# A change to a kernel

A Trainium2 kernel in raw Bass. Each change is traced through the code before it is run; then its result is given, and at the end why.

## The inputs

From the reference program:

~~~python
kernel_name = 'mk_gnn_ffn_d4_gnn_r16_f6a6ba'
~~~

The reference program's inputs, by name, type and shape:

~~~text
x: float32 [3125, 256]
src: int32 [50000]
dst: int32 [50000]
edge_weight: float32 [50000]
L0_ffn_Wg: float32 [256, 8]
L0_ffn_bg: float32 [8]
L0_ffn_bias: float32 [8]
L0_ffn_W1: float32 [8, 256, 512]
L0_ffn_b1: float32 [8, 512]
L0_ffn_W2: float32 [8, 512, 256]
L0_ffn_b2: float32 [8, 256]
L1_gnn_W1: float32 [256, 256]
L1_gnn_att_src1: float32 [1, 4, 64]
L1_gnn_att_dst1: float32 [1, 4, 64]
L1_gnn_b1: float32 [256]
L1_gnn_W2: float32 [256, 256]
L1_gnn_att_src2: float32 [1, 4, 64]
L1_gnn_att_dst2: float32 [1, 4, 64]
L1_gnn_b2: float32 [256]
L1_ffn_router_w: float32 [8, 256]
L1_ffn_w1: float32 [8, 256, 256]
L1_ffn_b1: float32 [8, 256]
L1_ffn_w2: float32 [8, 256, 256]
L1_ffn_b2: float32 [8, 256]
L2_gnn_W: float32 [256, 256]
L2_gnn_b: float32 [256]
L2_gnn_W1: float32 [256, 256]
L2_gnn_b1: float32 [256]
L2_gnn_W2: float32 [256, 256]
L2_gnn_b2: float32 [256]
L2_ffn_W_gat: float32 [256, 16]
L2_ffn_att_src: float32 [4, 4]
L2_ffn_att_dst: float32 [4, 4]
L2_ffn_b_gat: float32 [16]
L2_ffn_ln_gamma: float32 [16]
L2_ffn_ln_beta: float32 [16]
L2_ffn_W1: float32 [4, 256, 512]
L2_ffn_b1: float32 [4, 512]
L2_ffn_W2: float32 [4, 512, 256]
L2_ffn_b2: float32 [4, 256]
L2_ffn_edge_index: int32 [2, 65536]
L3_gnn_W1_l: float32 [256, 256]
L3_gnn_b1: float32 [256]
L3_gnn_W1_r: float32 [256, 256]
L3_gnn_W2_l: float32 [256, 256]
L3_gnn_b2: float32 [256]
L3_gnn_W2_r: float32 [256, 256]
L3_ffn_Wg: float32 [256, 8]
L3_ffn_bg: float32 [8]
L3_ffn_W1: float32 [8, 256, 1024]
L3_ffn_b1: float32 [8, 1024]
L3_ffn_W2: float32 [8, 1024, 256]
L3_ffn_b2: float32 [8, 256]
~~~

## The kernel

This version passes the check below. Parts that the changes do not touch are left out, as marked.

~~~python
import concourse.bass as bass
from concourse import mybir
from contextlib import ExitStack
F32 = mybir.dt.float32
I32 = mybir.dt.int32
U32 = mybir.dt.uint32
ALU = mybir.AluOpType
ACT = mybir.ActivationFunctionType
AX = mybir.AxisListType.X
DVE = mybir.EngineType.DVE
PE = mybir.EngineType.PE
RMAX = bass.bass_isa.ReduceOp.max
P = 128
N = 3125
D = 256
KD = D // P
NT = -(-N // P)
NPAD = NT * P
LAST = N - (NT - 1) * P
TG = 5
NG = NT // TG
HEADS = 4
LN_EPS = 1e-5
SLOPE = 0.2
EG = 4
GB = 4
AHEAD = GB - 1
U = EG * GB
CHUNK = 400
NCH = NPAD // CHUNK
GUARD = 60.0
SC = 8
class Edges:
    def __init__(self, name, count, parts, drops):
        self.name, self.parts, self.cols = name, parts, count // parts
        self.tiles = -(-(count // P + NT) // U) * U
        self.slots = P * self.tiles
        self.rows = self.slots + (count if drops else 0)
        self.drops = drops
def program(nc, a, out):
    LA = Edges("by_src", 50000, 125, False)
    LB = Edges("by_dst", 50000, 125, False)
    LF = Edges("by_ffn_dst", 65536, 128, True)
    TMAX = LF.tiles
    whole = ExitStack()
    with whole:
        scopes = [0]
        spent = []
        def scope(ctx):
# ... lines 50 to 55 left out
            def sb(name, shape, dt=F32):
                return ctx.enter_context(nc.sbuf_tensor(f"{name}_{n}", shape, dt))
            def pb(name, shape, dt=F32):
                return ctx.enter_context(nc.psum_tensor(f"{name}_{n}", shape, dt))
            def sem(name):
                s = nc.alloc_semaphore(f"{name}_{n}")
                ctx.callback(spent.append, s)
                return s
# ... lines 64 to 66 left out
        def hold(eng, sem, value):
            eng.wait_ge(sem, value)
            eng.sem_inc(passed, 1)
        def linker(eng, sem, base=0):
            at = [0]
            def link(ins):
                at[0] += 1
                ins.then_inc(sem, 1)
                if isinstance(base, int):
                    eng.wait_ge(sem, base + at[0])
                else:
                    hold(eng, sem, base + at[0])
            return link
        X = sb("X", [P, NT, D])
        ident = sb("ident", [P, P])
        iota_row = sb("iota_row", [P, P])
        before = sb("before", [P, P])
        ones = sb("ones", [P, P])
        eps = sb("eps", [P, 1])
        DINV = sb("DINV", [P, NT])
        list_dram = {e.name: nc.dram_tensor(f"list_{e.name}", [e.rows, 4], F32, kind="Internal").ap()
# ... lines 88 to 90 left out
        WGAT = D + HEADS
        WF = 16 + HEADS
        tab1 = [nc.dram_tensor(f"table_ones{i}", [NPAD, W1TAB], F32, kind="Internal").ap() for i in range(3)]
        tabg = [nc.dram_tensor(f"table_gat{i}", [NPAD, WGAT], F32, kind="Internal").ap() for i in range(2)]
        tabx = nc.dram_tensor("table_gcn", [NPAD, D], F32, kind="Internal").ap()
        tabf = nc.dram_tensor("table_ffn_gat", [NPAD, WF], F32, kind="Internal").ap()
# ... lines 97 to 103 left out
        def setup():
            with ExitStack() as ctx:
                sb, pb, sem = scope(ctx)
                C = LF.cols
# ... lines 108 to 138 left out
                with nc.Block() as block:
                    @block.sync
                    def _(sp):
                        def load(e, src, dst):
                            sp.dma_start(dst[0:e.parts, :], src.rearrange("(p c) -> p c", c=e.cols)).then_inc(loaded, 16)
# ... lines 144 to 176 left out
                    def _(dve):
# ... lines 178 to 185 left out
                        for n, e in enumerate((LA, LB, LF)):
# ... lines 187 to 205 left out
                            PER = 5
                            with dve.Fori(0, NT) as b:
                                at = [0]
                                def inner(ins, base=b * PER, at=at, n=n):
                                    at[0] += 1
                                    ins.then_inc(ranks[n], 1)
                                    dve.wait_ge(ranks[n], base + at[0])
# ... lines 213 to 230 left out
                                def inner2(ins, base=b * 3, at=at2, n=n):
                                    at[0] += 1
                                    ins.then_inc(bases[n], 1)
                                    dve.wait_ge(bases[n], base + at[0])
# ... lines 235 to 255 left out
                    def _(pe):
                        pe.wait_ge(made, 5)
                        for n, e in enumerate((LA, LB, LF)):
                            pe.wait_ge(totals, n + 1)
                            nc.tensor.matmul(pre[:, :], before[0:e.parts, :], tot[0:e.parts, :], start=True, stop=True)
                            nc.tensor.matmul(cnt[:, :], ones[0:e.parts, :], tot[0:e.parts, :], start=True, stop=True).then_inc(prefixed, 1)
# ... lines 262 to 264 left out
            def turn(h, first, n):
                nc.gpsimd.tensor_copy(stage[0:q, h, :, :], rec[e.name][0:q, bass.ds(first, SC), :]).then_inc(staged, 1)
                nc.gpsimd.tensor_copy(sti[0:q, h, :], adr[e.name][0:q, bass.ds(first, SC)]).then_inc(staged, 1)
                hold(pool, staged, n * 2 + 2)
                for c in range(SC):
                    pool.indirect_dma_start(list_dram[e.name], bass.IndirectOffsetOnAxis(sti[0:q, h, c:c + 1], 0),
                                            stage[0:q, h, c, :], None).then_inc(landed[h], 16)
# ... lines 272 to 285 left out
        def row_broadcast(v):
            return v.partition_broadcast(P)
        def ln_stats(dve, link, waits, i, st, mv, var_ready, rstd_ready, rstd):
            for j in range(TG):
                nc.vector.bn_stats(st[:, j, :], X[:, bass.ds(i * TG + j, 1), :].rearrange("p a d -> p (a d)")).then_inc(link, 1)
            hold(dve, link, i * (2 * TG) + TG)
            for j in range(TG):
                nc.vector.bn_aggr(mv[:, j, :], st[:, j, :]).then_inc(link, 1)
            hold(dve, link, i * (2 * TG) + 2 * TG)
            nc.vector.engine_nop().then_inc(var_ready, 1)
            hold(dve, rstd_ready, i + 1)
# ... lines 297 to 316 left out
                    psG = pb("psG", [P, TG, 8])
                if AD is not None:
                    sbc = sb("sbc", [P, width, c])
                    dbc = sb("dbc", [P, width, c])
                    tmp = sb("tmp", [P, 2, TG, width, c])
                    amax = sb("amax", [P, 64])
                    gmax = sb("gmax", [P, HEADS])
                    zt = sb("zt", [P, NT, HEADS])
                    ut = sb("ut", [P, NT, HEADS])
                loaded, stats, var_ready, sd_ready = sem("loaded"), sem("stats"), sem("var_ready"), sem("sd_ready")
                xs_ready, turned_s, turned_c, done = sem("xs_ready"), sem("turned_s"), sem("turned_c"), sem("done")
                mult, kept, chain, stored = sem("mult"), sem("kept"), sem("chain"), sem("stored")
                xtc, att, red, whole_s, gm = sem("xtc"), sem("att"), sem("red"), sem("whole_s"), sem("gm")
                nloads = 0
                loads = []
                if W is not None:
                    loads.append((Wsb[:, :, :], W.rearrange("(k p) n -> p k n", p=P)))
                if logits is not None:
                    loads += [(Wgs[:, k, 0:E], wg_view[:, k, :]) for k in range(KD)]
                    loads += [(bgb[:, n, :], row_broadcast(v)) for n, v in enumerate(bgs)]
                if AD is not None:
                    loads.append((sbc[:, :, :].rearrange("p h c -> p (h c)"), row_broadcast(attS)))
                    loads.append((dbc[:, :, :].rearrange("p h c -> p (h c)"), row_broadcast(attD)))
                with nc.Block() as block:
                    @block.sync
                    def _(sp):
                        for dst, s_ in loads:
                            sp.dma_start(dst, s_, allow_slow_non_contiguous=True).then_inc(loaded, 16)
                        if loads:
                            sp.wait_ge(loaded, 16 * len(loads))
                        if table is not None:
                            sp.wait_ge(whole_s, 1)
                            sp.dma_start(table.rearrange("(t p) w -> p t w", p=P), (TB if raw is None else raw)[:, :, :]).then_inc(stored, 16)
                            sp.wait_ge(stored, 16)
                    @block.scalar
                    def _(act):
                        if loads:
                            act.wait_ge(loaded, 16 * len(loads))
                        with act.Fori(0, NG) as i:
                            if ln:
                                act.wait_ge(var_ready, i + 1)
                                nc.scalar.activation(sd[:, :], mv[:, :, 1], ACT.Sqrt, bias=eps[:, 0:1]).then_inc(sd_ready, 1)
                            if turned:
                                act.wait_ge(turned_s, i * TG + TG)
                                for j in range(TG):
                                    nc.scalar.copy(xts[:, j, :, :].rearrange("p k n -> p (k n)"), psT[:, j // 2, j % 2, :]).then_inc(turned_c, 1)
                            if XT is not None:
                                for j in range(TG):
                                    nc.scalar.copy(XT[:, :, bass.ds((i * TG + j) * P, P)],
                                                   psT[:, j // 2, j % 2, :].rearrange("p (k n) -> p k n", k=KD)).then_inc(xtc, 1)
                            if W is not None:
                                act.wait_ge(mult, i * TG + TG)
                                for j in range(TG):
                                    nc.scalar.activation(TB[:, bass.ds(i * TG + j, 1), 0:nout].rearrange("p a d -> p (a d)"),
                                                         psL[:, j // 2, j % 2, 0:nout], ACT.Copy,
                                                         scale=1.0 if scale is None else scale[:, bass.ds(i * TG + j, 1)]).then_inc(kept, 1)
                    @block.gpsimd
                    def _(pool):
                        if AD is not None:
                            pool.wait_ge(gm, 1)
                            nc.gpsimd.partition_all_reduce(gmax[:, :], amax[:, 0:HEADS], P, RMAX).then_inc(gm, 1)
                    @block.tensor
                    def _(pe):
                        if turned:
                            if loads:
                                pe.wait_ge(loaded, 16 * len(loads))
                            with pe.Fori(0, NG) as i:
                                pe.wait_ge(xs_ready, i + 1)
                                for j in range(TG):
                                    for k in range(KD):
                                        m = nc.tensor.transpose(psT[:, j // 2, j % 2, k * P:(k + 1) * P], xs[:, j, k * P:(k + 1) * P], ident[:, :])
                                    m.then_inc(turned_s, 1)
                                for j in range(TG):
                                    pe.wait_ge(turned_c, i * TG + j + 1)
                                    if W is not None:
                                        for k in range(KD):
                                            m = nc.tensor.matmul(psL[:, j // 2, j % 2, 0:nout], xts[:, j, k, :], Wsb[:, k, :],
                                                                 start=(k == 0), stop=(k == KD - 1))
                                        m.then_inc(mult, 1)
                                    if logits is not None:
                                        for k in range(KD):
                                            m = nc.tensor.matmul(psG[:, j, 0:E], xts[:, j, k, :], Wgs[:, k, 0:E],
                                                                 start=(k == 0), stop=(k == KD - 1))
                                        m.then_inc(att, 1)
                    @block.vector
                    def _(dve):
                        if loads:
                            dve.wait_ge(loaded, 16 * len(loads))
                        if ones_col is not None:
                            nc.vector.memset((TB if raw is None else raw)[:, :, ones_col:ones_col + 1], 1.0).then_inc(done, 1)
                        else:
                            dve.sem_inc(done, 1)
                        with dve.Fori(0, NG) as i:
                            hold(dve, done, i + 1)
                            if ln:
                                ln_stats(dve, stats, None, i, st, mv, var_ready, sd_ready, rstd)
                                nc.vector.reciprocal(rstd[:, :], sd[:, :]).then_inc(chain, 1)
                                hold(dve, chain, i + 1)
                            for j in range(TG):
                                t = bass.ds(i * TG + j, 1)
                                dst = xs[:, j, :] if turned else TB[:, t, 0:D].rearrange("p a d -> p (a d)")
                                if ln:
                                    m = nc.vector.tensor_scalar(dst, X[:, t, :].rearrange("p a d -> p (a d)"), mv[:, j, 0:1],
                                                                rstd[:, j:j + 1], ALU.subtract, ALU.mult)
                                else:
                                    m = nc.vector.tensor_copy(dst, src[:, t, 0:D].rearrange("p a d -> p (a d)"))
                            m.then_inc(xs_ready, 1)
                            if raw is not None:
                                hold(dve, xs_ready, i + 1)
                                nc.vector.tensor_copy(raw[:, bass.ds(i * TG, TG), 0:D], xs[:, :, :]).then_inc(red, 1)
                                hold(dve, red, i + 1)
                            if resid:
                                hold(dve, xs_ready, i + 1)
                                xg = X[:, bass.ds(i * TG, TG), :]
                                nc.vector.tensor_tensor(xg, xg, xs[:, :, :], ALU.add).then_inc(red, 1)
                                hold(dve, red, i + 1)
                            if logits is not None:
                                hold(dve, att, (i + 1) * TG)
                                lg = LG[:, bass.ds(i * TG, TG), 0:E]
                                nb = len(bgs)
                                for n in range(max(nb, 1)):
                                    if nb == 0:
                                        nc.vector.tensor_copy(lg, psG[:, :, 0:E]).then_inc(whole_s, 1)
                                    else:
                                        in0 = psG[:, :, 0:E] if n == 0 else lg
                                        nc.vector.tensor_tensor(lg, in0, bgb[:, n:n + 1, :].to_broadcast([P, TG, E]), ALU.add).then_inc(whole_s, 1)
                                        hold(dve, whole_s, i * nb + n + 1)
                            if XT is not None:
                                hold(dve, xtc, (i + 1) * TG)
                            if W is not None:
                                hold(dve, kept, (i + 1) * TG)
                            if AD is not None:
                                h5 = TB[:, bass.ds(i * TG, TG), 0:width * c].rearrange("p t (h c) -> p t h c", h=width)
                                nc.vector.tensor_tensor(tmp[:, 0, :, :, :], h5, sbc[:, :, :].unsqueeze(1).to_broadcast([P, TG, width, c]), ALU.mult)
                                nc.vector.tensor_tensor(tmp[:, 1, :, :, :], h5, dbc[:, :, :].unsqueeze(1).to_broadcast([P, TG, width, c]), ALU.mult).then_inc(att, 1)
                                hold(dve, att, i + 1)
                                nc.vector.tensor_reduce(TB[:, bass.ds(i * TG, TG), width * c:width * c + width], tmp[:, 0, :, :, :], AX, ALU.add)
                                nc.vector.tensor_reduce(AD[:, bass.ds(i * TG, TG), 0:width], tmp[:, 1, :, :, :], AX, ALU.add).then_inc(red, 1)
                                hold(dve, red, i + 1)
                            nc.vector.engine_nop().then_inc(done, 1)
                        if AD is not None:
                            base = NG
                            As = TB[:, :, width * c:width * c + width]
                            link = linker(dve, red, base=NG)
                            nc.vector.tensor_reduce(amax[:, 0:HEADS], As.rearrange("p t h -> p h t"), AX, ALU.max).then_inc(gm, 1)
                            dve.wait_ge(gm, 2)
                            link(nc.vector.tensor_tensor(zt[:, :, :], AD[:, :, 0:HEADS], gmax[:, :].unsqueeze(1).to_broadcast([P, NT, HEADS]), ALU.add))
                            link(nc.vector.scalar_tensor_tensor(out=ut[:, :, :], in0=zt[:, :, :], scalar=SLOPE, in1=zt[:, :, :], op0=ALU.mult, op1=ALU.max))
                            link(nc.vector.tensor_tensor(zt[:, :, :], AD[:, :, 0:HEADS], As, ALU.add))
                            link(nc.vector.scalar_tensor_tensor(out=zt[:, :, :], in0=zt[:, :, :], scalar=SLOPE, in1=zt[:, :, :], op0=ALU.mult, op1=ALU.max))
                            link(nc.vector.scalar_tensor_tensor(out=AD[:, :, HEADS:2 * HEADS], in0=zt[:, :, :], scalar=GUARD, in1=ut[:, :, :], op0=ALU.add, op1=ALU.min))
                        if table is not None:
                            dve.wait_ge(done, NG + 1)
                            nc.vector.engine_nop().then_inc(whole_s, 1)
        def edge_sum(name, e, table, W, acc, AD=None, c=64):
            with ExitStack() as ctx:
                sb, pb, sem = scope(ctx)
                R = sb("R", [P, e.tiles + AHEAD * EG, 4])
                ids = sb("ids", [P, GB, EG], I32)
                G = sb("G", [P, GB, EG, W])
                S = sb("S", [P, GB, EG, P])
                psM = pb("psM", [P, EG, 512])
                if AD is not None:
                    St = sb("St", [P, GB, EG, P])
                    z = sb("z", [P, EG, HEADS])
                    psS = pb("psS", [P, 2, 512])
                    psE = pb("psE", [P, 2, 64, 2 * HEADS])
                loaded, ids_ready, s_ready = sem("loaded"), sem("ids_ready"), sem("s_ready")
                gathered = [sem(f"gathered{g}") for g in range(GB)]
                summed, added, cleared = sem("summed"), sem("added"), sem("cleared")
                turned_s, turned_c, fetched, scored, powered, weighed = (sem("turned_s"), sem("turned_c"), sem("fetched"),
                                                                       sem("scored"), sem("powered"), sem("weighed"))
                z_step = sem("z_step")
                trips = e.tiles // U
                FREE = (GB - 1) * EG
                on_act = 3 if AD is not None and c == 64 else 0
                shares = (on_act > 0) + (on_act < EG)
                with nc.Block() as block:
                    @block.sync
                    def _(sp):
                        sp.dma_start(R[:, 0:e.tiles, :], list_dram[e.name][0:e.slots, :].rearrange("(p t) r -> p t r", p=P)).then_inc(loaded, 16)
                        sp.wait_ge(loaded, 16)
                    @block.scalar
                    def _(act):
                        def take_ids(i, k0):
                            if i is None:
                                act.wait_ge(summed, k0 * EG + EG)
                                src = R[:, k0 * EG:k0 * EG + EG, 0]
                            else:
                                act.wait_ge(summed, i * U + (k0 * EG + EG))
                                src = R[:, bass.ds(i * U + k0 * EG, EG), 0]
                            nc.scalar.copy(ids[:, k0 % GB, :], src).then_inc(ids_ready, 1)
                        def keep_turned(i, k0):
                            act.wait_ge(turned_s, k0 + 1 if i is None else i * GB + (k0 + 1))
                            nc.scalar.copy(St[:, k0 % GB, :, :].rearrange("p j n -> p (j n)"), psS[:, k0 % 2, :]).then_inc(turned_c, 1)
                        def weigh_rows(g):
                            for j in range(on_act):
                                for h in range(HEADS):
                                    part = G[:, g, j, h * c:(h + 1) * c]
                                    m = nc.scalar.activation(part, part, ACT.Copy, scale=G[:, g, j, HEADS * c + h:HEADS * c + h + 1])
                            m.then_inc(weighed, 1)
                        act.wait_ge(loaded, 16)
                        act.wait_ge(cleared, 1)
                        for k in range(AHEAD):
                            take_ids(None, k)
                        if AD is not None:
                            keep_turned(None, 0)
                            keep_turned(None, 1)
                            act.wait_ge(scored, 1)
                            nc.scalar.activation(G[:, 0, :, HEADS * c:HEADS * c + HEADS], z[:, :, :], ACT.Exp).then_inc(powered, 1)
                            if on_act:
                                act.wait_ge(powered, 1)
                                weigh_rows(0)
                        with act.Fori(0, trips) as i:
                            for g in range(GB):
                                take_ids(i, g + AHEAD)
                                if AD is not None:
                                    keep_turned(i, g + 2)
                                    act.wait_ge(scored, i * GB + (g + 2))
                                    nc.scalar.activation(G[:, (g + 1) % GB, :, HEADS * c:HEADS * c + HEADS], z[:, :, :], ACT.Exp).then_inc(powered, 1)
                                    if on_act:
                                        act.wait_ge(powered, i * GB + (g + 2))
                                        weigh_rows((g + 1) % GB)
                    @block.gpsimd
                    def _(pool):
                        def gather(g):
                            for j in range(EG):
                                pool.indirect_dma_start(G[:, g, j, :], None, table,
                                                        bass.IndirectOffsetOnAxis(ids[:, g, j:j + 1], 0)).then_inc(gathered[g], 16)
                        with pool.Fori(0, trips) as i:
                            for g in range(GB):
                                hold(pool, ids_ready, i * GB + (g + 1))
                                gather(g)
                        if AD is not None:
                            pool.wait_ge(ids_ready, trips * GB + 1)
                            gather(0)
                    @block.tensor
                    def _(pe):
                        def turn(i, k0):
                            g = k0 % GB
                            hold(pe, s_ready, k0 + 1 if i is None else i * GB + (k0 + 1))
                            for j in range(EG):
                                m = nc.tensor.transpose(psS[:, k0 % 2, j * P:(j + 1) * P], S[:, g, j, :], ident[:, :])
                            m.then_inc(turned_s, 1)
                        def fetch(i, k0, bl):
                            g = k0 % GB
                            pe.wait_ge(turned_c, k0 + 1 if i is None else i * GB + (k0 + 1))
                            for j in range(EG):
                                m = nc.tensor.matmul(psE[:, k0 % 2, j, :], St[:, g, j, :],
                                                     AD[:, bass.ds(bl[j], 1), :].rearrange("p a h -> p (a h)"), start=True, stop=True)
                            m.then_inc(fetched, 1)
                        pe.sem_inc(summed, FREE)
                        pe.wait_ge(cleared, 1)
                        for j in range(EG):
                            nc.tensor.matmul(psM[:, j, 0:W], S[:, GB - 1, j, :], G[:, GB - 1, j, :], start=True, stop=True).then_inc(summed, 1)
                        if AD is not None:
                            _, bl = nc.values_load_multi_w_load_instructions(
                                blk[e.name][0:1, EG:3 * EG], engines=[PE], min_val=0, max_val=NT - 1,
                                skip_runtime_bounds_check_because="the chip clamps the block to the last one")
                            for k in range(2):
                                turn(None, k)
                                fetch(None, k, bl[k * EG:(k + 1) * EG])
                        with pe.Fori(0, trips) as i:
                            if AD is not None:
                                _, bl = nc.values_load_multi_w_load_instructions(
                                    blk[e.name][0:1, bass.ds(i * U + 3 * EG, U)], engines=[PE], min_val=0, max_val=NT - 1,
                                    skip_runtime_bounds_check_because="the chip clamps the block to the last one")
                            for g in range(GB):
                                if AD is not None:
                                    turn(i, g + 2)
                                    pe.wait_ge(weighed, (i * GB + (g + 1)) * shares)
                                else:
                                    pe.wait_ge(s_ready, i * GB + (g + 1))
                                    pe.wait_ge(gathered[g], i * (16 * EG) + 16 * EG)
                                for j in range(EG):
                                    pe.wait_ge(added, i * U + (g * EG + j + 1 + EG))
                                    nc.tensor.matmul(psM[:, j, 0:W], S[:, g, j, :], G[:, g, j, :], start=True, stop=True).then_inc(summed, 1)
                                if AD is not None:
                                    fetch(i, g + 2, bl[g * EG:(g + 1) * EG])
                    @block.vector
                    def _(dve):
                        def make_s(i, k0, j):
                            t = slice(k0 * EG + j, k0 * EG + j + 1) if i is None else bass.ds(i * U + (k0 * EG + j), 1)
                            m = nc.vector.tensor_scalar(S[:, k0 % GB, j, :], iota_row[:, :], R[:, t, 1:2].rearrange("p a r -> p (a r)"),
                                                        R[:, t, 2:3].rearrange("p a r -> p (a r)"), ALU.is_equal, ALU.mult)
                            if j == EG - 1:
                                m.then_inc(s_ready, 1)
                        def add_up(i, n0, b):
                            dve.wait_ge(summed, n0 + FREE + 1 if i is None else i * U + (n0 + FREE + 1))
                            dve.wait_ge(added, n0 + EG if i is None else i * U + (n0 + EG))
                            ab = acc[:, bass.ds(b, 1), 0:W].rearrange("p a d -> p (a d)")
                            nc.vector.tensor_tensor(ab, ab, psM[:, n0 % EG, 0:W], ALU.add).then_inc(added, 1)
                        def score(i, k0):
                            g = k0 % GB
                            gas = G[:, g, :, HEADS * c:HEADS * c + HEADS]
                            dve.wait_ge(fetched, k0 + 1 if i is None else i * GB + (k0 + 1))
                            there = (k0 // GB + 1) * (16 * EG)
                            dve.wait_ge(gathered[g], there if i is None else i * (16 * EG) + there)
                            nc.vector.tensor_tensor(z[:, :, :], gas, psE[:, k0 % 2, 0:EG, 0:HEADS], ALU.add).then_inc(z_step, 1)
                            dve.wait_ge(z_step, 2 * k0 + 1 if i is None else i * (2 * GB) + (2 * k0 + 1))
                            nc.vector.scalar_tensor_tensor(out=z[:, :, :], in0=z[:, :, :], scalar=SLOPE, in1=z[:, :, :], op0=ALU.mult, op1=ALU.max).then_inc(z_step, 1)
                            dve.wait_ge(z_step, 2 * k0 + 2 if i is None else i * (2 * GB) + (2 * k0 + 2))
                            nc.vector.tensor_tensor(z[:, :, :], z[:, :, :], psE[:, k0 % 2, 0:EG, HEADS:2 * HEADS], ALU.subtract).then_inc(scored, 1)
                        nc.vector.memset(R[:, e.tiles:, 1:4], -1.0)
                        nc.vector.memset(R[:, e.tiles:, 0:1], 0.0)
                        nc.vector.memset(S[:, GB - 1, :, :], 0.0)
                        nc.vector.memset(G[:, GB - 1, :, :], 0.0).then_inc(cleared, 1)
                        dve.wait_ge(loaded, 16)
                        for k in range(AHEAD):
                            for j in range(EG):
                                make_s(None, k, j)
                        nc.vector.memset(acc[:, :, 0:W], 0.0).then_inc(added, EG)
                        if AD is not None:
                            score(None, 0)
                        with dve.Fori(0, trips) as i:
                            _, bl = nc.values_load_multi_w_load_instructions(
                                blk[e.name][0:1, bass.ds(i * U, U)], engines=[DVE], min_val=0, max_val=NT - 1,
                                skip_runtime_bounds_check_because="the chip clamps the block to the last one")
                            for g in range(GB):
                                if AD is not None:
                                    if on_act < EG:
                                        dve.wait_ge(powered, i * GB + (g + 1))
                                        gas = G[:, g, on_act:, HEADS * c:HEADS * c + HEADS]
                                        gh = G[:, g, on_act:, 0:HEADS * c].rearrange("p j (h c) -> p j h c", h=HEADS)
                                        nc.vector.tensor_tensor(gh, gh, gas.unsqueeze(3).to_broadcast([P, EG - on_act, HEADS, c]), ALU.mult).then_inc(weighed, 1)
                                    for j in range(EG):
                                        add_up(i, g * EG + j, bl[g * EG + j])
                                    score(i, g + 1)
                                    for j in range(EG):
                                        make_s(i, g + AHEAD, j)
                                else:
                                    for j in range(EG):
                                        add_up(i, g * EG + j, bl[g * EG + j])
                                        make_s(i, g + AHEAD, j)
                        _, bl = nc.values_load_multi_w_load_instructions(
                            blk[e.name][0:1, e.tiles:e.tiles + EG], engines=[DVE], min_val=0, max_val=NT - 1,
                            skip_runtime_bounds_check_because="the chip clamps the block to the last one")
                        for j in range(EG):
                            add_up(None, e.tiles + j, bl[j])
        def sweep(per, steps, trips=NG, waits=None):
            with ExitStack() as ctx:
                _, _, sem = scope(ctx)
                chain = sem("chain")
                with nc.Block() as block:
                    @block.vector
                    def _(dve):
                        with dve.Fori(0, trips) as i:
                            steps(linker(dve, chain, i * per), bass.ds(i * TG, TG))
        def tiles_bc(v, n):
            return v.unsqueeze(1).to_broadcast([P, TG, n])
        def bias_load(dst, v):
            with ExitStack() as ctx:
                _, _, sem = scope(ctx)
                there = sem("there")
                with nc.Block() as block:
                    @block.sync
                    def _(sp):
                        sp.dma_start(dst, row_broadcast(v)).then_inc(there, 16)
                        sp.wait_ge(there, 16)
        def attention_end(TB, AD, acc, c, bias, into):
            with ExitStack() as ctx:
                sb, _, sem = scope(ctx)
                z = sb("z", [P, NT, HEADS])
                own = sb("own", [P, NT, HEADS])
                rden = sb("rden", [P, NT, HEADS])
                bb = sb("bb", [P, HEADS * c])
                chain, scored, powered, there = sem("chain"), sem("scored"), sem("powered"), sem("there")
                done = sem("done")
                As = TB[:, :, HEADS * c:HEADS * c + HEADS]
                with nc.Block() as block:
                    @block.sync
                    def _(sp):
                        sp.dma_start(bb[:, :], row_broadcast(bias)).then_inc(there, 16)
                        sp.wait_ge(there, 16)
                    @block.scalar
                    def _(act):
                        act.wait_ge(scored, 1)
                        nc.scalar.activation(own[:, :, :], z[:, :, :], ACT.Exp).then_inc(powered, 1)
                    @block.vector
                    def _(dve):
                        link = linker(dve, chain)
                        link(nc.vector.tensor_tensor(z[:, :, :], As, AD[:, :, 0:HEADS], ALU.add))
                        link(nc.vector.scalar_tensor_tensor(out=z[:, :, :], in0=z[:, :, :], scalar=SLOPE, in1=z[:, :, :], op0=ALU.mult, op1=ALU.max))
                        nc.vector.tensor_tensor(z[:, :, :], z[:, :, :], AD[:, :, HEADS:2 * HEADS], ALU.subtract).then_inc(scored, 1)
                        dve.wait_ge(powered, 1)
                        link(nc.vector.tensor_tensor(rden[:, :, :], acc[:, :, HEADS * c:HEADS * c + HEADS], own[:, :, :], ALU.add))
                        link(nc.vector.reciprocal(rden[:, :, :], rden[:, :, :]))
                        dve.wait_ge(there, 16)
                        with dve.Fori(0, NG) as i:
                            t = bass.ds(i * TG, TG)
                            step = linker(dve, done, i * 5)
                            h4 = TB[:, t, 0:HEADS * c].rearrange("p t (h c) -> p t h c", h=HEADS)
                            a4 = acc[:, t, 0:HEADS * c].rearrange("p t (h c) -> p t h c", h=HEADS)
                            step(nc.vector.tensor_tensor(h4, h4, own[:, t, :].unsqueeze(3).to_broadcast([P, TG, HEADS, c]), ALU.mult))
                            step(nc.vector.tensor_tensor(a4, a4, h4, ALU.add))
                            step(nc.vector.tensor_tensor(a4, a4, rden[:, t, :].unsqueeze(3).to_broadcast([P, TG, HEADS, c]), ALU.mult))
                            av = acc[:, t, 0:HEADS * c]
                            step(nc.vector.tensor_tensor(av, av, tiles_bc(bb[:, :], HEADS * c), ALU.add))
                            into(step, t, av)
        def gates(LG, gT, E):
            with ExitStack() as ctx:
                sb, pb, sem = scope(ctx)
                M8 = sb("M8", [P, NT, 8])
                I8 = sb("I8", [P, NT, 8], U32)
                If = sb("If", [P, NT, 8])
                dd = sb("dd", [P, NT, 1])
                ee = sb("ee", [P, NT, 1])
                den = sb("den", [P, NT, 1])
                w2 = sb("w2", [P, NT, 1])
                ga = sb("ga", [P, NT, 8])
                gb = sb("gb", [P, NT, 8])
                ps = pb("ps", [8, 2, 4, P])
                best, found, chain, dready, eready = sem("best"), sem("found"), sem("chain"), sem("dready"), sem("eready")
                gready, turned, copied = sem("gready"), sem("turned"), sem("copied")
                quads = -(-NT // 4)
                with nc.Block() as block:
                    @block.vector
                    def _(dve):
                        link = linker(dve, chain)
                        if E < 8:
                            link(nc.vector.memset(LG[:, :, E:8], -3.0e38))
                        for t in range(NT):
                            nc.vector.max(M8[:, t, :], LG[:, t, :]).then_inc(best, 1)
                        dve.wait_ge(best, NT)
                        for t in range(NT):
                            nc.vector.max_index(I8[:, t, :], M8[:, t, :], LG[:, t, :]).then_inc(found, 1)
                        nc.vector.tensor_tensor(dd[:, :, :], M8[:, :, 1:2], M8[:, :, 0:1], ALU.subtract).then_inc(dready, 1)
                        dve.wait_ge(found, NT)
                        link(nc.vector.tensor_copy(If[:, :, :], I8[:, :, :]))
                        dve.wait_ge(eready, 1)
                        link(nc.vector.tensor_scalar(den[:, :, :], ee[:, :, :], 1.0, None, ALU.add))
                        link(nc.vector.reciprocal(den[:, :, :], den[:, :, :]))
                        link(nc.vector.tensor_tensor(w2[:, :, :], ee[:, :, :], den[:, :, :], ALU.mult))
                        io = iota_row[:, 0:8].unsqueeze(1).to_broadcast([P, NT, 8])
                        def bc(v):
                            return v.to_broadcast([P, NT, 8])
                        link(nc.vector.tensor_tensor(ga[:, :, :], io, bc(If[:, :, 0:1]), ALU.is_equal))
                        link(nc.vector.tensor_tensor(ga[:, :, :], ga[:, :, :], bc(den[:, :, :]), ALU.mult))
                        link(nc.vector.tensor_tensor(gb[:, :, :], io, bc(If[:, :, 1:2]), ALU.is_equal))
                        link(nc.vector.tensor_tensor(gb[:, :, :], gb[:, :, :], bc(w2[:, :, :]), ALU.mult))
                        nc.vector.tensor_tensor(ga[:, :, :], ga[:, :, :], gb[:, :, :], ALU.add).then_inc(gready, 1)
                        for q in range(quads):
                            n = min(4, NT - 4 * q)
                            dve.wait_ge(turned, q + 1)
                            nc.vector.tensor_copy(gT[:, 4 * q * P:(4 * q + n) * P], ps[:, q % 2, 0:n, :].rearrange("e n p -> e (n p)")).then_inc(copied, 1)
                    @block.scalar
                    def _(act):
                        act.wait_ge(dready, 1)
                        nc.scalar.activation(ee[:, :, :], dd[:, :, :], ACT.Exp).then_inc(eready, 1)
                    @block.tensor
                    def _(pe):
                        pe.wait_ge(gready, 1)
                        for q in range(quads):
                            if q >= 2:
                                pe.wait_ge(copied, q - 1)
                            for n in range(min(4, NT - 4 * q)):
                                m = nc.tensor.transpose(ps[:, q % 2, n, :], ga[:, 4 * q + n, :], ident[:, :])
                            m.then_inc(turned, 1)
        def experts(name, XT, gT, accT, E, Hd, func, w1, b1, w2, b2, beside=None):
            nh = Hd // P
            with ExitStack() as ctx:
                sb, pb, sem = scope(ctx)
                w1s = sb("w1s", [P, 2, KD, Hd])
                w2s = sb("w2s", [P, 2, nh, D])
                Ht = sb("Ht", [P, 2, nh, CHUNK])
                b1r = sb("b1r", [E * nh, P])
                b1t = sb("b1t", [P, E * nh])
                b1e = sb("b1e", [P, 2, nh])
                b2s = sb("b2s", [E, D])
                sel = sb("sel", [E, 2, P])
                gBs = sb("gBs", [P, 2, CHUNK])
                tmp = sb("tmp", [P, 2, CHUNK])
                psH = pb("psH", [P, 2, 512])
                psY = pb("psY", [P, 2, KD, 512])
                psG = pb("psG", [P, 2, 512])
                loaded = [sem(f"weights{s}") for s in range(2)]
                small, turned, b1_ready = sem("small"), sem("turned"), sem("b1_ready")
                sel_ready, hidden, activated, gated, summed = sem("sel_ready"), sem("hidden"), sem("activated"), sem("gated"), sem("summed")
                gcopied, weighed, added, started, b2_sum, bsel = sem("gcopied"), sem("weighed"), sem("added"), sem("started"), sem("b2_sum"), sem("bsel")
                w1v = w1.rearrange("e (k p) h -> e p k h", p=P)
                w2v = w2.rearrange("e (k p) d -> e p k d", p=P)
                PAIRS = NCH // 2
                with nc.Block() as block:
                    @block.sync
                    def _(sp):
                        sp.dma_start(b1r[:, :], b1.rearrange("e (h p) -> (e h) p", p=P)).then_inc(small, 16)
                        sp.dma_start(b2s[:, :], b2).then_inc(small, 16)
                        with sp.Fori(0, E // 2) as i:
                            for s in range(2):
                                sp.wait_ge(started, i * 2 + s + 1)
                                sp.dma_start(w1s[:, s, :, :], w1v[bass.ds(i * 2 + s, 1)].rearrange("a p k h -> p (a k) h")).then_inc(loaded[s], 16)
                                sp.dma_start(w2s[:, s, :, :], w2v[bass.ds(i * 2 + s, 1)].rearrange("a p k d -> p (a k) d")).then_inc(loaded[s], 16)
                        for s in range(2):
                            sp.wait_ge(loaded[s], 32 * (E // 2))
                        sp.wait_ge(small, 32)
                    if beside is not None:
                        @block.gpsimd
                        def _(pool):
                            beside(pool)
# ... lines 816 to 906 left out
                    def _(act):
                        with act.Fori(0, NG) as i:
                            act.wait_ge(added, i + 1)
                            for j in range(TG):
                                nc.scalar.copy(y[:, j, :, :], accT[:, :, bass.ds((i * TG + j) * P, P)]).then_inc(copied, 1)
                    @block.tensor
                    def _(pe):
                        with pe.Fori(0, NG) as i:
                            for j in range(TG):
                                pe.wait_ge(copied, i * TG + j + 1)
                                for k in range(KD):
                                    m = nc.tensor.transpose(ps[:, j // 2, j % 2, k * P:(k + 1) * P], y[:, j, k, :], ident[:, :])
                                m.then_inc(turned, 1)
                    @block.vector
                    def _(dve):
                        dve.sem_inc(added, 1)
                        with dve.Fori(0, NG) as i:
                            dve.wait_ge(turned, i * TG + TG)
                            for j in range(TG):
                                xv = X[:, bass.ds(i * TG + j, 1), :].rearrange("p a d -> p (a d)")
                                m = nc.vector.tensor_tensor(xv, xv, ps[:, j // 2, j % 2, :], ALU.add)
                            m.then_inc(added, 1)
                    if last:
                        @block.sync
                        def _(sp):
                            sp.wait_ge(added, NG + 1)
                            sp.dma_start(out[0:(NT - 1) * P, :].rearrange("(t p) d -> p t d", p=P), X[:, 0:NT - 1, :]).then_inc(stored, 16)
                            sp.dma_start(out[(NT - 1) * P:N, :], X[0:LAST, NT - 1, :]).then_inc(stored, 16)
                            sp.wait_ge(stored, 32)
        def add_to_x(bias_row, parts_of):
            def steps(link, t):
                for v in parts_of:
                    link(nc.vector.tensor_tensor(X[:, t, :], X[:, t, :], v[:, t, 0:D], ALU.add))
                if bias_row is not None:
                    link(nc.vector.tensor_tensor(X[:, t, :], X[:, t, :], tiles_bc(bias_row[:, :], D), ALU.add))
            sweep(len(parts_of) + (bias_row is not None), steps)
        with ExitStack() as ctx:
            sb, pb, sem = scope(ctx)
            TB = sb("TB", [P, NT, W1TAB])
# ... lines 946 to 955 left out
                    def _(dve):
                        link = linker(dve, chain)
                        link(nc.vector.tensor_scalar(deg[:, :], acc[:, :, D], 1.0, None, ALU.add))
                        nc.vector.tensor_scalar(safe[:, :], deg[:, :], 2e-35, None, ALU.max).then_inc(safe_ready, 1)
                        dve.wait_ge(rooted, 1)
                        link(nc.vector.reciprocal(safe[:, :], safe[:, :]))
                        link(nc.vector.tensor_scalar(deg[:, :], deg[:, :], 0.0, None, ALU.is_gt))
                        link(nc.vector.tensor_tensor(DINV[:, :], safe[:, :], deg[:, :], ALU.mult))
                    @block.scalar
                    def _(act):
                        act.wait_ge(safe_ready, 1)
                        nc.scalar.activation(safe[:, :], safe[:, :], ACT.Sqrt).then_inc(rooted, 1)
        def expert_layer(name, E, Hd, func, wg_view, gate_biases, w1, b1, w2, b2, resid=False, beside=None, last=False):
            with ExitStack() as ctx:
                sb, pb, sem = scope(ctx)
                XT = sb("XT", [P, KD, NPAD])
                accT = sb("accT", [P, KD, NPAD])
                gT = sb("gT", [8, NPAD])
                LG = sb("LG", [P, NT, 8])
                prep(name, True, X, None, 0, None, XT=XT, logits=(LG, None, gate_biases, E, wg_view), resid=resid)
                gates(LG, gT, E)
                experts(name, XT, gT, accT, E, Hd, func, w1, b1, w2, b2, beside)
                experts_end(accT, last)
        def scattering(ctx, e):
            sb, _, sem = scope(ctx)
            sti = sb("sti", [P, 2, SC], I32)
            stage = sb("stage", [P, 2, SC, 4])
            staged = sem("staged")
            landed = [sem(f"landed{q}") for q in range(2)]
            return lambda pool: scatter(pool, e, sti, stage, staged, landed)
# ... lines 986 to 991 left out
        with ExitStack() as ctx:
            sb, pb, sem = scope(ctx)
            TB = sb("TB", [P, NT, WGAT])
            acc = sb("acc", [P, NT, WGAT])
            AD = sb("AD", [P, NT, 2 * HEADS])
            def relu_into(step, t, v):
                step(nc.vector.tensor_scalar(v, v, 0.0, None, ALU.max))
            def x_into(step, t, v):
                step(nc.vector.tensor_tensor(X[:, t, :], X[:, t, :], v, ALU.add))
# ... lines 1001 to 1011 left out
        with ExitStack() as ctx:
            sb, pb, sem = scope(ctx)
            TB = sb("TB", [P, NT, D])
# ... lines 1015 to 1019 left out
            def normed(link, t):
                av = acc[:, t, :]
                link(nc.vector.tensor_tensor(av, av, TB[:, t, :], ALU.add))
                link(nc.vector.tensor_tensor(av, av, DINV[:, t].unsqueeze(2).to_broadcast([P, TG, D]), ALU.mult))
                link(nc.vector.tensor_tensor(av, av, tiles_bc(bb[:, :], D), ALU.add))
# ... lines 1025 to 1027 left out
            def hidden(link, t):
                link(nc.vector.tensor_tensor(TB[:, t, :], TB[:, t, :], tiles_bc(bb[:, :], D), ALU.add))
                link(nc.vector.tensor_scalar(TB[:, t, :], TB[:, t, :], 0.0, None, ALU.max))
# ... lines 1031 to 1034 left out
        with ExitStack() as ctx:
            sb, pb, sem = scope(ctx)
            XT = sb("XT", [P, KD, NPAD])
            accT = sb("accT", [P, KD, NPAD])
            gT = sb("gT", [8, NPAD])
            LG = sb("LG", [P, NT, 8])
            with ExitStack() as c2:
                sb, pb, sem = scope(c2)
                TB = sb("TB", [P, NT, WF])
                acc = sb("acc", [P, NT, WF])
                AD = sb("AD", [P, NT, 2 * HEADS])
# ... lines 1046 to 1077 left out
                        def _(act):
                            act.wait_ge(var_ready, 1)
                            nc.scalar.activation(var[:, :, :], var[:, :, :], ACT.Sqrt, bias=eps[:, 0:1], scale=1 / 16).then_inc(rooted, 1)
# ... lines 1081 to 1083 left out
        with ExitStack() as ctx:
            sb, pb, sem = scope(ctx)
            raw = sb("raw", [P, NT, W1TAB])
            TR = sb("TR", [P, NT, D])
# ... lines 1088 to 1090 left out
            def mean_in(link, t):
                link(nc.vector.tensor_scalar(rdeg[:, t], acc[:, t, D], 1.0, None, ALU.max))
                link(nc.vector.reciprocal(rdeg[:, t], rdeg[:, t]))
                link(nc.vector.tensor_tensor(acc[:, t, 0:D], acc[:, t, 0:D], rdeg[:, t].unsqueeze(2).to_broadcast([P, TG, D]), ALU.mult))
            def hidden3(link, t):
                av = acc[:, t, 0:D]
                link(nc.vector.tensor_tensor(av, av, TR[:, t, :], ALU.add))
                link(nc.vector.tensor_tensor(av, av, tiles_bc(bb[:, :], D), ALU.add))
                link(nc.vector.tensor_scalar(av, av, 0.0, None, ALU.max))
# ... lines 1100 to 1111 left out
def kernel(**inputs):
# ... lines 1113 to 1117 left out
    for name in inputs:
        v = _np.ascontiguousarray(inputs[name])
        arrays[f"in_{name}"] = v
        args[name] = nc.dram_tensor(f"in_{name}", v.shape, mybir.dt.from_np(v.dtype), kind="ExternalInput").ap()
    out = nc.dram_tensor("out_0", (N, D), F32, kind="ExternalOutput").ap()
# ... lines 1123 to 1126 left out
~~~

## The check

Each version is built for the chip and then run in the instruction-level simulator with its race detector on. The run must end, and the outputs must be finite and agree with the reference within bounds. A version can fail by a data race, a semaphore race, a deadlock, NaN or inf, wrong values, a read of memory that it has not written, or a refusal by the build. The simulator fills memory that was never written with NaN and refuses most reads of bytes that still belong to an earlier tile.

## Change 1, to the kernel above

~~~diff
--- before.py
+++ after.py
@@ -489,7 +489,7 @@
                 z_step = sem("z_step")
                 trips = e.tiles // U
                 FREE = (GB - 1) * EG
-                on_act = 3 if AD is not None and c == 64 else 0
+                on_act = 4 if AD is not None and c == 64 else 0
                 shares = (on_act > 0) + (on_act < EG)
                 with nc.Block() as block:
                     @block.sync
~~~

### Trace

1. The diff has one hunk, in `edge_sum`. For `AD is not None and c == 64`, `on_act` goes from 3 to 4. It touches:
   - `shares`, used in the PE wait on `weighed`;
   - the row range of `weigh_rows` on ACT;
   - the guard `if on_act < EG:` on DVE, and with it a wait on `powered`, a multiply of `G` and one `weighed` increment.

   No buffer changes size.

2. Counts on `weighed`. `EG = 4`, so `shares = (4 > 0) + (4 < 4) = 1`. ACT posts one increment per group through `m.then_inc(weighed, 1)`. PE waits for `(i * GB + (g + 1)) * shares`: 1 for group 0, 4 for group 3 and 5 for group 4. Each is met by ACT's increment for that same group. Is any row left unweighed? `for j in range(on_act)` covers rows 0..3 of `G[:, g, j, ...]`, so all rows are multiplied. The count and the arithmetic both close.

3. Indexing and completion on ACT. `G[:, g, 3, 0:64]` is in bounds, and its scale column `HEADS * c + h` is 256..259 of W = 260. The scale was written by the Exp into `G[:, 0, :, 256:260]`, and `act.wait_ge(powered, 1)` stands before `weigh_rows(0)`. In the loop, `act.wait_ge(powered, i * GB + (g + 2))` does the same job. ACT executes its queue in FIFO order, and the increment sits on the last activation. This closes.

4. Waits that went with the DVE block. `dve.wait_ge(powered, i * GB + (g + 1))` is no longer issued. It ordered the multiply after the Exp. It also told DVE that the Exp of group g had finished reading `z`. The tile `z` is `[P, EG, HEADS]`, one copy with no group index. Does anything else keep `score(i, g + 1)` from writing `z` before that Exp has read it?

5. First trip, i = 0, g = 0. Before the loop, `score(None, 0)` ends with `.then_inc(scored, 1)`. ACT then passes `act.wait_ge(scored, 1)` and reads `z[:, :, :]` in its Exp, raising `powered` to 1. DVE goes on into the loop:
   - `add_up` for n0 = 0..3 waits `summed` >= 13..16. These come from `pe.sem_inc(summed, 12)` and the four zero matmuls, which depend only on `cleared`.
   - Its `added` waits are 4..7, from DVE's own memset and additions.
   - `score(0, 1)` waits `fetched` >= 2. That is `fetch(None, 1)`, which needs `turned_c` >= 2 from `keep_turned(None, 1)`. ACT issues this copy before the Exp, so it says nothing about the Exp.
   - It waits `gathered[1]` >= 64. That needs `ids_ready` >= 2, from `take_ids(None, 1)`, also before the Exp.

   Next comes `nc.vector.tensor_tensor(z[:, :, :], gas, psE[...], ALU.add)`, a write of `z`. None of these waits includes `powered` reaching 1, so the Exp's read and this write are unordered.

6. Middle trip, general group g. DVE's `add_up` for the last tile of group g waits `summed` >= 4g + 16. That is the last matmul of group g - 1, which needed `weighed` >= g, hence `powered` >= g. The Exp that reads the `z` of group g is the one raising `powered` to g + 1. `fetched` >= g + 2 comes from PE after group g - 1's matmuls and after `keep_turned` of group g + 1. ACT issues that copy just before `act.wait_ge(scored, ...)` and the Exp of group g. `gathered` for group g + 1 depends on still earlier ACT work. The chain is short by one group on every pass, the last included.

7. Could the intermediate DVE work serve as an order? `make_s` and the additions take time, but no semaphore runs from the Exp to the next write. The reverse wait, `act.wait_ge(scored, ...)`, orders the read only after its own group's score. The suspicion stands.

8. Remaining places:
   - `psE[:, k0 % 2]`: its rewrite for group k0 follows the matmuls of group k0 - 2, which needed the Exp and therefore `scored` of that group. Closed.
   - `G` slot reuse: `take_ids` waits `summed` >= 4·k0 + 4, the last matmul of group k0 - 4. Closed.
   - `S` reuse: `make_s` of group g + 3 follows `add_up` of group g, hence the matmuls of g - 1 and the earlier transposes. PE matmuls complete in program order. Closed.
   - Deadlock: a DVE wait was removed and `weighed` still has its producer. None appears.
   - The guarded slice `G[:, g, on_act:, ...]` is never built when it would be empty.

9. The call sites with `c = 64` are in left-out lines. The default `c=64` and the `WGAT` buffers of width 256 + 4 show the path is meant for the wide attention layers.

10. Weighing: the unordered pair on `z` (ACT Exp read, DVE write of the next score) exists from the first group. Wrong values would follow only if the write actually overtook the read, while a race detector needs only the missing order. The forecast is a data race on `z`.

Verdict before the run: it fails with a data race (chance of passing: 4 in 100).

### Result

The version failed with a data race.

~~~text
RaceCondition: Single-core race (core 0)
WRITE(z_19) without proper synchronization with prior op READ(z_19) which is Activation instruction #576, but this WRITE is only synchronized with Activation instructions through #575.
Prior Instruction I-3352 : ACT Activation wait:S[scored_19]>=1 out=[dt.float32@G_19_set+256:[[4160, 128], [260, 4], [1, 4]]] in=[dt.float32@z_19_set:[[16, 128], [1, 16]], 0, 1, 0] func=ActivationFunctionType.Exp  update:S[powered_19]++1
Current Instruction I-4101 : DVE TensorTensor wait:S[gathered1_19]>=R[DVE_tmp_4098] out=[dt.float32@z_19_set:[[16, 128], [1, 16]]] in=[dt.float32@G_19_set+1296:[[4160, 128], [260, 4], [1, 4]], dt.float32@psE_19_set+512:[[1024, 128], [8, 4], [1, 4]]] op=AluOpType.add  update:S[z_step_19]++1
~~~

## Trying a fix

Step 5 found this: Activation #576 (I-3352, `scored_19`>=1) is group 0's Exp reading `z_19`; I-4101, with `gathered1_19`, `G_19_set+1296` and `psE_19_set+512`, is `score(0, 1)` overwriting it, synchronized only through #575. DVE needs its `powered` wait even without a multiply.

~~~diff
--- before.py
+++ after.py
@@ -635,6 +635,6 @@
                             for g in range(GB):
                                 if AD is not None:
+                                    dve.wait_ge(powered, i * GB + (g + 1))
                                     if on_act < EG:
-                                        dve.wait_ge(powered, i * GB + (g + 1))
                                         gas = G[:, g, on_act:, HEADS * c:HEADS * c + HEADS]
                                         gh = G[:, g, on_act:, 0:HEADS * c].rearrange("p j (h c) -> p j h c", h=HEADS)
~~~

With the wait outside the guard, DVE reaches `score(i, g + 1)` only after `powered` counts group g's Exp, so its read of `z` precedes the write on every pass. The count is the kernel's own, at its old place. That Exp needs group g's score, already issued, and matmuls only through group g - 2, so no deadlock cycle appears. `weighed` keeps one ACT increment per group. A hidden race around ACT's fourth row is the remaining, small risk. Chance of passing: 95 in 100.

The patched version passed the check.

The run confirms that the `powered` wait outside `if on_act < EG:` closes the race and that no second fault shows; the patched version was not run on a chip. It cures the fault and keeps the fourth row on ACT. It gives up the overlap of group g's `add_up` calls with that group's Exp, which the unchanged kernel lacked too. A wait just before `score(i, g + 1)` would leave that overlap.

## Why change 1 failed

A buffer, or a slot of one, may be written again only when waits, directly or through a chain, order the write after every other engine's reads of the old contents; `z` has a single copy, so each group's score needs that order. The race detector enforces this, and the Trainium skill's architecture overview calls unsynchronised concurrent access to the same memory a real hazard. Before the change, the multiply's wait on `powered` protected `z` as well. A chip is exposed too, but whether the write would overtake the Exp was not run.

The trace in hindsight. Steps 4, 5 and 6 decided the case, and they hold. Step 4 asked what the removed wait had also protected, step 5 followed the first group, and step 6 showed that the gap recurs: `summed` >= 4g + 16 proves only `powered` >= g, while the Exp of group g raises it to g + 1.

The pass of the patched version agrees with steps 2 and 8 on `shares = 1` and on the slot reuse. Step 9 rested on left-out call sites; the 260-wide rows of `G` in the message confirm the wide path.

To carry over. When a changed work split makes a guarded block vanish, list the waits inside it and check, for each buffer or slot that is written again, such as `z`, whether one of them was the only order between another engine's read and the next write.
